# A change to a kernel

A Trainium2 kernel in Tile for eight cores. Each change is traced through the code before it is run; then its result is given, and at the end why.

## The inputs

From the reference program:

~~~python
kernel_name = 'mk_seq_preln_d1_jaxref_r4_cc7249'
~~~

The reference program's inputs, by name, type and shape, before any split over the cores:

~~~text
L0_attn_x: bfloat16 [16, 512, 256]
L0_attn_Wq: bfloat16 [256, 256]
L0_attn_bq: bfloat16 [256]
L0_attn_Wk: bfloat16 [256, 256]
L0_attn_bk: bfloat16 [256]
L0_attn_Wv: bfloat16 [256, 256]
L0_attn_bv: bfloat16 [256]
L0_attn_Wo: bfloat16 [256, 256]
L0_ffn_router_w: bfloat16 [8, 256]
L0_ffn_router_b: bfloat16 [8]
L0_ffn_temperature: bfloat16 [1]
L0_ffn_wg: bfloat16 [8, 256, 512]
L0_ffn_wp: bfloat16 [8, 256, 512]
L0_ffn_wo: bfloat16 [8, 512, 256]
~~~

## The kernel

This version passes the check below. Parts that the changes do not touch are left out, as marked.

~~~python
from concourse import bass, mybir
from concourse.masks import make_identity
from concourse.libnrt import PhysicalAddress, get_dma_mask_from_physical, logical_to_physical_core_id
FP = mybir.dt.float32
BF = mybir.dt.bfloat16
U32 = mybir.dt.uint32
A = mybir.ActivationFunctionType
O = mybir.AluOpType
X = mybir.AxisListType.X
CAP = 168
ROWS = 192
def input_shard_spec():
    return {"L0_attn_x": (("core_a", "core_b", "hbm"), None, None)}
def kernel(tc, ins, outs):
    nc = tc.nc
    v, s, g_, pe = nc.vector, nc.scalar, nc.gpsimd, nc.tensor
    x = ins["L0_attn_x"]
    out = outs[0]
    ALL = [list(range(8))]
    with tc.sbuf_pool(name="const", bufs=1) as cp, tc.sbuf_pool(name="work", bufs=2) as wp_, \
            tc.psum_pool(name="pm", bufs=2) as pm:
        ES = {mybir.EngineType.PE, mybir.EngineType.Activation, mybir.EngineType.DVE}
# ... lines 23 to 26 left out
        xs = cp.tile([128, 8, 256], BF, name="xs")
        wn = {}
        for nm in ("k", "q"):
            wn[nm] = cp.tile([128, 2, 256], BF, name="wn" + nm)
        def ldx(eng, c0, n):
            b = c0 // 4
            eng.dma_start(out=xs[:, c0:c0 + n, :], in_=x[b].rearrange("(c p) e -> p c e", p=128)[:, c0 - 4 * b:c0 - 4 * b + n, :])
        def ldw(eng, t, nm):
            eng.dma_start(out=t[:], in_=ins[nm][:, :].rearrange("(c p) e -> p c e", p=128))
# ... lines 36 to 39 left out
        wv_n = cp.tile([128, 2, 256], BF, name="wvn")
        bqk = cp.tile([4, 2, 4, 32], BF, name="bqk")
        bv = cp.tile([128, 256], BF, name="bv")
        ident = cp.tile([128, 128], BF, name="ident")
        make_identity(nc, ident[:])
        halfc = cp.tile([128, 4], FP, name="halfc")
# ... lines 46 to 50 left out
        warm = cp.tile([128, 4], FP, name="warm")
# ... lines 52 to 54 left out
        wo_n = cp.tile([128, 2, 256], BF, name="won")
        nc.sync.dma_start(out=wo_n[:], in_=ins["L0_attn_Wo"][:, :].rearrange("(c p) e -> p c e", p=128))
        rb = cp.tile([128, 8], BF, name="rb")
        nc.sync.dma_start(out=rb[:], in_=ins["L0_ffn_router_b"][:].partition_broadcast(128))
        tmp = cp.tile([128, 1], BF, name="tmp")
        nc.sync.dma_start(out=tmp[:], in_=ins["L0_ffn_temperature"][:].partition_broadcast(128))
        rw_n = cp.tile([8, 256], BF, name="rwn")
        nc.sync.dma_start(out=rw_n[:], in_=ins["L0_ffn_router_w"][:, :])
        xrT = []
        for b in range(2):
            t = cp.tile([128, 2, 512], BF, name=f"xrT{b}")
            nc.sync.dma_start_transpose(out=t[:], in_=x[b])
            xrT.append(t)
        wg = cp.tile([128, 8, 2, 512], BF, name="wg")
        wpp = cp.tile([128, 8, 2, 512], BF, name="wpp")
        wo = cp.tile([128, 8, 4, 256], BF, name="wo")
# ... lines 71 to 74 left out
        ohs = [[cp.tile([128, 4, 2, ROWS], BF, name=f"oh{b}{k}") for k in range(4)] for b in range(2)]
        hs = [cp.tile([128, 4, ROWS], BF, name=f"h{k}") for k in range(4)]
        ind = cp.tile([128, 4], FP, name="ind")
        sel4 = ident[:].rearrange("p (a b) -> p a b", a=4)
        augq = cp.tile([128, 512], BF, name="augq")
        augk = cp.tile([128, 512], BF, name="augk")
        v.memset(augq[:], 0.0)
        wT = {}
        for nm in ("k", "q"):
            wT[nm] = cp.tile([128, 2, 16, 32], BF, name="wT" + nm)
# ... lines 85 to 93 left out
        bqkf = {nm: cp.tile([128, 4], FP, name=f"bf{nm}") for nm in ("q", "k")}
        identf = cp.tile([128, 128], FP, name="identf")
        ones = cp.tile([128, 128], FP, name="ones")
        onesb = cp.tile([128, 128], BF, name="onesb")
        io8i = cp.tile([128, 8], mybir.dt.int32, name="io8i")
        io8 = cp.tile([128, 8], FP, name="io8")
        base8 = cp.tile([128, 8], FP, name="base8")
        triu = cp.tile([128, 128], BF, name="triu")
        ioci = cp.tile([128, CAP], mybir.dt.int32, name="ioci")
        ioc = cp.tile([128, CAP], BF, name="ioc")
# ... lines 104 to 121 left out
        invT = cp.tile([128, 1], FP, name="invT")
        sumrw = cp.tile([128, 8], FP, name="sumrw")
        rwT = cp.tile([128, 2, 8], BF, name="rwT")
        woT = cp.tile([128, 2, 272], BF, name="woT")
        wvT = cp.tile([128, 2, 256], BF, name="wvT")
        def mm(shape, dt=FP, nm="mm"):
            return pm.tile(list(shape), dt, name=nm, tag="mm")
        def prep_qk(nm, eng):
            pt = mm([128, 2, 256], BF)
            for c in range(2):
                for f in range(2):
                    pe.transpose(pt[:, c, 128 * f:128 * f + 128], wn[nm][:, f, 128 * c:128 * c + 128], ident[:])
            src = pt[:].rearrange("p c (h d) -> p c h d", h=16)
            (s.copy if eng is s else v.tensor_copy)(wT[nm][:, :, :, 0:16], src)
        def prep_v():
            pt = mm([128, 2, 256], BF)
            for c in range(2):
                for f in range(2):
                    pe.transpose(pt[:, c, 128 * f:128 * f + 128], wv_n[:, f, 128 * c:128 * c + 128], ident[:])
            v.tensor_copy(wvT[:], pt[:])
        def prep_o():
            pt = mm([128, 2, 256], BF)
            for c in range(2):
                for f in range(2):
                    pe.transpose(pt[:, c, 128 * f:128 * f + 128], wo_n[:, f, 128 * c:128 * c + 128], ident[:])
            v.tensor_copy(woT[:, :, 0:256], pt[:])
            ptr = mm([128, 2, 8], BF)
            for c in range(2):
                pe.transpose(ptr[:, c, :], rw_n[:, 128 * c:128 * c + 128], ident[0:8, 0:8])
            v.tensor_copy(rwT[:], ptr[:])
        def prep_r():
# ... lines 153 to 158 left out
            mh = wp_.tile([128, 2, 8], FP, name="mh")
# ... lines 160 to 165 left out
        def lnstats(src):
            st = wp_.tile([128, 4, 6], FP, name="st1")
            mv = wp_.tile([128, 4, 2], FP, name="mv1")
            rs = wp_.tile([128, 4], FP, name="rs1")
            for c in range(4):
                v.bn_stats(st[:, c, :], src[:, c, :])
                v.bn_aggr(mv[:, c, :], st[:, c, :])
            g_.tensor_scalar(rs[:], mv[:, :, 1], 1e-5, None, O.add)
            g_.tensor_tensor(rs[:], rs[:], halfc[:], O.pow)
            return mv, rs
        def lnapply(src, dst, mv, rs, eng):
            for c in range(4):
                eng.tensor_scalar(dst[:, c, :], src[:, c, :], mv[:, c, 0:1], rs[:, c:c + 1], O.subtract, O.mult)
        def tr_tok(src, dst, copy):
            pt = mm([128, 2, 512], BF)
            for e in range(2):
                for c in range(4):
                    pe.transpose(pt[:, e, 128 * c:128 * c + 128], src[:, c, 128 * e:128 * e + 128], ident[:])
            copy(dst[:], pt[:])
# ... lines 185 to 187 left out
        for b in range(2):
            qT.append(ap_.tile([128, 4, 512], BF, name=f"qt{b}"))
            kT.append(ap_.tile([128, 4, 512], BF, name=f"kt{b}"))
            va = ap_.tile([128, 4, 16, 32], BF, name=f"va{b}")
            vA.append(va)
            xT1.append(ap_.tile([128, 2, 512], BF, name=f"xT{b}"))
        def ln1(b, eng):
            xn = ap_.tile([128, 4, 256], BF, name="xn", bufs=1)
            src = xs[:, 4 * b:4 * b + 4]
            lnapply(src, xn, *lnstats(src), eng)
            return xn
        def qk(b, gi, nm, cuts=(0, 512), dst=None, xT=None):
            dst = (qT[b] if nm == "q" else kT[b])[:, gi, :] if dst is None else dst[:]
            xT = xT or xT1[b]
            ps = mm([128, 512])
            for c in range(2):
                pe.matmul(ps[:], wT[nm][:, c, 4 * gi:4 * gi + 4, :].rearrange("p a b -> p (a b)"), xT[:, c, :], start=c == 0, stop=c == 1)
            for lo, hi in zip(cuts, cuts[1:]):
                v.scalar_tensor_tensor(dst[:, lo:hi], ps[:, lo:hi], bqkf[nm][:, gi:gi + 1], aug[nm][:, lo:hi], O.add, O.add)
        def vproj(b, t2, dst=None, xT=None):
            dst, xT = dst or vA[b], xT or xT1[b]
            ps = mm([128, 2, 256])
            for t in range(2):
                for c in range(2):
                    pe.matmul(ps[:, t, :], xT[:, c, 128 * (2 * t2 + t):128 * (2 * t2 + t) + 128], wvT[:, c, :], start=c == 0, stop=c == 1)
            v.tensor_tensor(dst[:, 2 * t2:2 * t2 + 2, :, 0:16], ps[:].rearrange("p t (h d) -> p t h d", h=16),
                            bv[:].rearrange("p (h d) -> p h d", h=16).unsqueeze(1).to_broadcast([128, 2, 16, 16]), O.add)
        mine = [cp.tile([128, 1024], BF, name=f"mine{b}") for b in range(2)]
        rcp = cp.tile([128, 2, 4, 2, 8], FP, name="rcp")
        attk = [cp.tile([128, 4, 256], BF, name=f"attk{b}") for b in range(2)]
        def scores(u, pr):
            b, gi, kc = u
            ps = psc.tile([128, 2, 512], FP, name="ps", tag="ps")
            for j in range(2):
                r = 32 * (2 * pr + j)
                pe.matmul(ps[:, j, :], kT[b][r:r + 32, gi, 128 * kc:128 * kc + 128], qT[b][r:r + 32, gi, :],
                          start=True, stop=True, tile_position=(r, 0))
            return ps
        def expo(ps):
            p = ap_.tile([128, 2, 512], BF, name="p", bufs=15)
            s.activation(p[:], ps[:], A.Exp, scale=0.25)
            return p
        po = [None]
# ... lines 231 to 245 left out
        def wt(nm, shape=(128, 4, 8), dt=FP):
            return wp_.tile(list(shape), dt, name=nm)
        def b4(a):
            return a.unsqueeze(2).to_broadcast([128, 4, 8])
        def b8(a):
            return a.unsqueeze(1).to_broadcast([128, 4, 8])
        res = [None, None]
        state = [{}, {}]
        fl = cp.tile([128, 4], FP, name="fl")
        def after(b, tail):
            ev = v.tensor_copy
            def ev2(dst, src):
                s.copy(dst[:, 0], src[:, 0])
                v.tensor_copy(dst[:, 1], src[:, 1])
            st = state[b]
            def keep(key, make):
                if key not in st:
                    st[key] = make()
                return st[key]
            def s_att():
                st["aT"] = wp_.tile([128, 2, 512], BF, name="aT", bufs=1)
                tr_tok(attk[b], st["aT"], ev2 if tail else ev)
                keep("x1", lambda: wp_.tile([128, 4, 256], FP, name="x1"))
                keep("L", lambda: wt("L"))
                keep("st", lambda: wt("st", (128, 4, 6)))
                keep("mv", lambda: wt("mv", (128, 4, 2)))
                keep("rs", lambda: wt("rs", (128, 4)))
                keep("xn", lambda: wp_.tile([128, 4, 256], BF, name="xn2"))
            def s_wo(ts):
                def go():
                    for t in ts:
# ... lines 277 to 279 left out
                        for c in range(2):
                            pe.matmul(ps[:, 256:264], xrT[b][:, c, 128 * t:128 * t + 128], rwT[:, c, :], start=False, stop=c == 1 and not tail)
                        if tail:
                            pe.matmul(ps[:, 0:256], ident[:], xs[:, 4 * b + t, :], start=False, stop=True)
                            s.copy(st["x1"][:, t, :], ps[:, 0:256])
                        else:
                            v.tensor_tensor(st["x1"][:, t, :], ps[:, 0:256], xs[:, 4 * b + t, :], O.add)
                        v.tensor_reduce(st["L"][:, t, :], ps[:, 256:272].rearrange("p (a e) -> p e a", a=2), X, O.add)
                        if tail:
                            v.bn_stats(st["st"][:, t, :], ps[:, 0:256])
                            v.bn_aggr(st["mv"][:, t, :], st["st"][:, t, :])
                    for t in () if tail else ts:
                        v.bn_stats(st["st"][:, t, :], st["x1"][:, t, :])
                        v.bn_aggr(st["mv"][:, t, :], st["st"][:, t, :])
                return go
            def s_ln():
                mv, rs, L = st["mv"], st["rs"], st["L"]
                g_.tensor_scalar(rs[:], mv[:, :, 1], 1e-5, None, O.add)
                g_.tensor_tensor(rs[:], rs[:], halfc[:], O.pow)
                t1 = wt("t1")
                v.tensor_tensor(t1[:], b4(mv[:, :, 0]), b8(sumrw[:]), O.mult)
                v.tensor_tensor(L[:], L[:], t1[:], O.subtract)
                v.tensor_tensor(L[:], L[:], b4(rs[:]), O.mult)
                v.tensor_tensor(L[:], L[:], b8(rb[:]), O.add)
                rm = wt("rm", (128, 4))
                v.tensor_reduce(rm[:], L[:], X, O.max)
                v.tensor_tensor(L[:], L[:], b4(rm[:]), O.subtract)
                lnapply(st["x1"], st["xn"], mv, rs, g_)
                g_.tensor_tensor(st["x1"][:], st["x1"][:], st["xn"][:], O.add)
            def s_c1():
                pt = mm([8, 4, 128])
                for t in range(4):
                    pe.transpose(pt[:, t, :], st["L"][:, t, :], identf[:])
                keep("cm", lambda: wt("cm", (8, 1)))
                v.tensor_reduce(st["cm"][:], pt[:].rearrange("p a b -> p (a b)"), X, O.max)
            def s_c2():
                pcm = mm([128, 8])
                pe.matmul(pcm[:], st["cm"][:].to_broadcast([8, 128]), identf[0:8, 0:8], start=True, stop=True)
                L = st["L"]
                v.tensor_tensor(L[:], L[:], b8(pcm[:]), O.subtract)
                keep("K", lambda: wt("K"))
            def s_c3():
                L = st["L"]
                s.activation(st["K"][:], L[:], A.Exp, scale=invT[:])
                keep("r", lambda: wt("rsk", (128, 4)))
                keep("c", lambda: wt("csk", (128, 8)))
                keep("G", lambda: wt("G"))
                keep("R", lambda: wt("R", dt=BF))
                v.tensor_reduce(st["r"][:], st["K"][:], X, O.add)
                v.reciprocal(st["r"][:], st["r"][:])
                v.tensor_tensor(st["R"][:], st["K"][:], b4(st["r"][:]), O.mult)
            def s_it(it):
                def go():
                    K, r, c, G = st["K"], st["r"], st["c"], st["G"]
                    pc = mm([128, 8])
                    for t in range(4):
                        pe.matmul(pc[:], onesb[:], st["R"][:, t, :], start=t == 0, stop=t == 3)
                    v.reciprocal(c[:], pc[:])
                    v.tensor_tensor(G[:], K[:], b8(c[:]), O.mult)
                    if it < 2:
                        v.tensor_reduce(r[:], G[:], X, O.add)
                        v.reciprocal(r[:], r[:])
                        v.tensor_tensor(st["R"][:], K[:], b4(r[:]), O.mult)
                    else:
                        s_m()
                return go
            def s_m():
                r, G = st["r"], st["G"]
                v.tensor_tensor(G[:], G[:], b4(r[:]), O.mult)
                m8 = keep("m8", lambda: wt("m8"))
                ix = wt("ix", dt=U32)
                for t in range(4):
                    v.max(m8[:, t, :], G[:, t, :])
                for t in range(4):
                    v.max_index(ix[:, t, :], m8[:, t, :], G[:, t, :])
                ixf = wt("ixf", (128, 4, 2))
                v.tensor_copy(ixf[:], ix[:, :, 0:2])
                o1 = keep("o1", lambda: wt("o1"))
                m = keep("m", lambda: wt("m", dt=BF))
                v.tensor_tensor(o1[:], b8(io8[:]), b4(ixf[:, :, 0]), O.is_equal)
                v.tensor_tensor(m[:], b8(io8[:]), b4(ixf[:, :, 1]), O.is_equal)
                v.tensor_tensor(m[:], o1[:], m[:], O.add)
                st["oh"] = ohs[b]
            def s_top():
                m = st["m"]
                pr = mm([128, 4, 8])
                pe.matmul(pr[:], triu[:], m[:], start=True, stop=False)
                for d in range(1, 4):
                    pe.matmul(pr[:, d:4, :], onesb[:], m[:, 0:4 - d, :], start=False, stop=d == 3)
                rk = keep("rk", lambda: wt("rk"))
                v.scalar_tensor_tensor(rk[:], pr[:], 1.0, m[:], O.add, O.mult)
                v.tensor_scalar(rk[:], rk[:], -1.0, None, O.add)
                v.tensor_reduce(fl[:, 1 + b:2 + b], rk[:].rearrange("p a b -> p (a b)"), X, O.max)
                if b:
                    v.tensor_scalar(fl[:, 1:3], fl[:, 1:3], float(CAP), None, O.is_ge)
            def s_gates():
                G, m, m8 = st["G"], st["m"], st["m8"]
                q = wt("q", (128, 4))
                v.tensor_reduce(q[:], G[:], X, O.add)
                v.tensor_scalar(q[:], q[:], 1e-8, 1e-8, O.add, O.mult)
                v.tensor_tensor(q[:], q[:], m8[:, :, 0], O.add)
                v.tensor_tensor(q[:], q[:], m8[:, :, 1], O.add)
                v.reciprocal(q[:], q[:])
                gk = keep("gk", lambda: wt("gk", (128, 4, 2)))
                v.tensor_tensor(gk[:], m8[:, :, 0:2], q[:].unsqueeze(2).to_broadcast([128, 4, 2]), O.mult)
                gw = keep("gw", lambda: wt("gw", dt=BF))
                v.tensor_tensor(G[:], G[:], m[:], O.mult)
                v.tensor_tensor(gw[:], G[:], b4(q[:]), O.mult)
                keep("idx", lambda: wt("idx", (128, 2, 4), U32))
                v.tensor_scalar(keep("ov", lambda: wt("ov"))[:], st["rk"][:], float(CAP), None, O.is_ge)
                res[b] = (st["xn"], st["x1"], gw, st["oh"], st["idx"], gk)
            def rows_ops():
                pos, p1, rows = wt("pos"), wt("p1"), wt("rows", (128, 2, 4))
                rk, m, ov = st["rk"], st["m"], st["ov"]
                return [
                    lambda: v.tensor_tensor(pos[:], rk[:], b8(base8[:]), O.add),
                    lambda: v.scalar_tensor_tensor(pos[:], ov[:], 4096.0, pos[:], O.mult, O.add),
                    lambda: v.tensor_scalar(pos[:], pos[:], 4.0 * ROWS if b else 8.0 * ROWS, None, O.min),
                    lambda: v.tensor_tensor(p1[:], st["o1"][:], pos[:], O.mult),
                    lambda: v.tensor_tensor(pos[:], m[:], pos[:], O.mult),
                    lambda: v.tensor_reduce(rows[:, 0, :], p1[:], X, O.add),
                    lambda: v.tensor_reduce(rows[:, 1, :], pos[:], X, O.add),
                    lambda: v.tensor_tensor(rows[:, 1, :], rows[:, 1, :], rows[:, 0, :], O.subtract),
                    lambda: v.tensor_copy(st["idx"][:], rows[:]),
                ]
            def s_rows():
                for f in rows_ops():
                    f()
            st["rows_ops"] = rows_ops
            def oh_ops(k):
                return [lambda e=e, t=t: v.tensor_scalar(st["oh"][k][:, t, e, 0:CAP], ioc[:], st["rk"][:, t, 2 * k + e:2 * k + e + 1], None, O.is_equal)
                        for e in range(2) for t in range(4)]
            st["oh_ops"] = oh_ops
            def s_oh(k, v=v):
                def go():
                    for e in range(2):
                        for t in range(4):
                            v.tensor_scalar(st["oh"][k][:, t, e, 0:CAP], ioc[:], st["rk"][:, t, 2 * k + e:2 * k + e + 1], None, O.is_equal)
                return go
            wos = [s_wo(range(4))] if tail else [s_wo((0, 1)), s_wo((2, 3))]
            return [s_att] + wos + [s_ln, s_c1] + ([lambda: (s_c2(), s_c3())] if tail else [s_c2, s_c3]) + [s_it(i) for i in range(3)] + [s_top] + ([s_oh(0), s_gates, s_oh(3, g_), s_oh(1), s_oh(2)] if tail else
                    [s_oh(0), s_gates, s_oh(1, g_), s_oh(2, g_), s_oh(3)]) + [s_rows]
        tp_ = ptl = None
        def tm(shape, dt=FP):
            return ptl.tile(list(shape), dt, name="tm", tag="tm") if phase[0] else mm(shape, dt)
        phase = [0]
        def copy(dst, src):
            (s.copy if phase[0] else v.tensor_copy)(dst, src)
        yd = [nc.dram_tensor("yd0", [8 * ROWS + 1, 256], BF), nc.dram_tensor("yd1", [4 * ROWS + 1, 256], BF)]
        zrow = cp.tile([1, 256], BF, name="zrow")
        v.memset(zrow[:], 0.0)
        for b in range(2):
            nc.sync.dma_start(out=yd[b][(8 - 4 * b) * ROWS:(8 - 4 * b) * ROWS + 1, :], in_=zrow[:])
        class Sparse:
            def __init__(self, b):
                self.b = b
                self.xg, self.H, self.PO = {}, {}, {}
                self.xn, self.acc, self.gw, self.oh, self.idx, self.gk = res[b]
                self.ohf = [o[:].rearrange("p t e s -> p t (e s)") for o in self.oh]
            def gather(self, e):
                pgt = tm([128, 2, CAP])
                for d in range(2):
                    for t in range(4):
                        pe.matmul(pgt[:, d, :], self.xn[:, t, 128 * d:128 * d + 128], self.oh[e // 2][:, t, e % 2, 0:CAP], start=t == 0, stop=t == 3)
                xg = cp.tile([128, 2, CAP], BF, name="xg", bufs=6)
                self.xg[e] = xg
                return lambda: copy(xg[:], pgt[:])
            def gates(self):
                self.gs = tp_.tile([128, 12, 2], FP, name="gs")
                self.ohT = tp_.tile([128, 6, 512], BF, name="ohT")
                gsp = mm([128, 12, 2])
                for T in range(6, 12):
                    k = T // 3
                    for t in range(4):
                        pe.matmul(gsp[:, T, :], self.ohf[k][:, t, 128 * (T % 3):128 * (T % 3) + 128], self.gw[:, t, 2 * k:2 * k + 2], start=t == 0, stop=t == 3)
                return lambda: v.tensor_copy(self.gs[:, 6:12, :], gsp[:, 6:12, :])
            def gp(self, e, f2):
                if not f2:
                    self.H[e] = hs[e % 4]
                if not phase[0]:
                    for f in (2 * f2, 2 * f2 + 1):
                        ps = mm([128, 2, CAP])
                        for k, w in enumerate((wg, wpp)):
                            for c in range(2):
                                pe.matmul(ps[:, k, :], w[:, e, c, 128 * f:128 * f + 128], self.xg[e][:, c, :], start=c == 0, stop=c == 1)
                        rg = cp.tile([128, 2, CAP], BF, name="rg", bufs=3)
                        v.tensor_scalar(rg[:, 0, :], ps[:, 0, :], 0.0, None, O.max)
                        v.tensor_tensor(self.H[e][:, f, 0:CAP], ps[:, 1, :], rg[:, 0, :], O.mult)
                    return None
                pg = tm([128, 2, CAP])
                pp = tm([128, 2, CAP])
                for w, dst in ((wg, pg), (wpp, pp)):
                    for f in range(2):
                        for c in range(2):
                            pe.matmul(dst[:, f, :], w[:, e, c, 128 * (2 * f2 + f):128 * (2 * f2 + f) + 128], self.xg[e][:, c, :], start=c == 0, stop=c == 1)
                def ev():
                    rg = cp.tile([128, 2, CAP], BF, name="rg", bufs=3)
                    s.activation(rg[:], pg[:], A.Relu)
                    v.tensor_tensor(self.H[e][:, 2 * f2:2 * f2 + 2, 0:CAP], pp[:], rg[:], O.mult)
                return ev
            def trans(self, ep, half):
                tiles = (3 * ep + 1, 3 * ep + 2) if half else (3 * ep,)
                pT = mm([128, len(tiles), 512], BF)
                for k, T in enumerate(tiles):
                    for t in range(4):
                        pe.transpose(pT[:, k, 128 * t:128 * t + 128], self.ohf[ep][:, t, 128 * (T % 3):128 * (T % 3) + 128], ident[:])
                return lambda: v.tensor_copy(self.ohT[:, tiles[0] - 6:tiles[-1] - 5, :], pT[:])
            def yy(self, ep):
                if not ep:
                    self.Y = (tp_ if self.b else cp).tile([128, 12, 256], BF, name=f"Y{self.b}")
                y0, y1, y2 = tm([128, 256]), tm([128, 256]), tm([128, 256])
                H0, H1 = self.H[2 * ep], self.H[2 * ep + 1]
                for f in range(4):
                    pe.matmul(y0[:], H0[:, f, 0:128], wo[:, 2 * ep, f, :], start=f == 0, stop=f == 3)
                for f in range(4):
                    pe.matmul(y1[0:64, :], H0[:, f, 128:192], wo[:, 2 * ep, f, :], start=f == 0, stop=f == 3, tile_position=(0, 0))
                    pe.matmul(y1[64:128, :], H1[:, f, 0:64], wo[:, 2 * ep + 1, f, :], start=f == 0, stop=f == 3, tile_position=(0, 64))
                for f in range(4):
                    pe.matmul(y2[:], H1[:, f, 64:192], wo[:, 2 * ep + 1, f, :], start=f == 0, stop=f == 3)
                def ev():
                    T, Y = 3 * ep, self.Y
                    if not self.b or ep < 2:
                        for k, y in enumerate((y0, y1, y2)):
                            s.copy(Y[:, T + k, :], y[:])
                        nc.sync.dma_start(out=yd[self.b][128 * T:128 * T + 384, :].rearrange("(k p) d -> p k d", p=128), in_=Y[:, T:T + 3, :])
                        return
                    gs = self.gs
                    s.mul(Y[:, T, :], y0[:], gs[:, T, 0:1])
                    s.mul(Y[0:64, T + 1, :], y1[0:64, :], gs[0:64, T + 1, 0:1])
                    s.mul(Y[64:128, T + 1, :], y1[64:128, :], gs[64:128, T + 1, 1:2])
                    s.mul(Y[:, T + 2, :], y2[:], gs[:, T + 2, 1:2])
                return ev
            def out(self, t):
                return mine[self.b][:, 256 * t:256 * t + 256]
            def comb(self, t, last):
                if not last:
                    self.PO[t] = tm([128, 256])
                po = self.PO[t]
                for T in range(9, 12) if last else range(6, 9):
                    pe.matmul(po[:], self.ohT[:, T - 6, 128 * t:128 * t + 128], self.Y[:, T, :], start=T == 6, stop=T == 11)
                if not last:
                    return None
                return lambda: v.tensor_tensor(self.out(t), po[:], self.acc[:, t, :], O.add)
            def fetch(self):
                self.yg = tp_.tile([128, 2, 4, 256], BF, name="yg", bufs=2)
                for t in range(4):
                    for k in range(2):
                        g_.indirect_dma_start(out=self.yg[:, k, t, :], out_offset=None, in_=yd[self.b][:, :],
                                              in_offset=bass.IndirectOffsetOnAxis(ap=self.idx[:, k, t:t + 1], axis=0))
            def mix(self, t):
                acc, gk = self.acc[:, t, :], self.gk
                v.scalar_tensor_tensor(acc, self.yg[:, 0, t, :], gk[:, t, 0:1], acc, O.mult, O.add)
                v.scalar_tensor_tensor(acc if self.b else self.out(t), self.yg[:, 1, t, :], gk[:, t, 1:2], acc, O.mult, O.add)
        drip = []
        def run(seq, n=1):
            ev = None
            for f in seq:
                nev = f()
                if ev:
                    ev()
                ev = nev
                for _ in range(min(n, len(drip))):
                    drip.pop(0)()
                yield
            if ev:
                ev()
        def pieces_a(S):
            seq = [lambda: S.gather(0), lambda: S.gather(1)]
            for ep in range(4):
                for e in (2 * ep, 2 * ep + 1):
                    seq += [lambda e=e: S.gp(e, 0), lambda e=e: S.gp(e, 1)]
                    if e + 2 < 8:
                        seq.append(lambda e=e: S.gather(e + 2))
                    if e == 2 * ep and ep:
                        seq.append(lambda ep=ep: S.yy(ep - 1))
            return run(seq + [lambda: None, lambda: S.yy(3)])
        def pieces_b(S, Sa):
            seq = [lambda: S.gather(0), lambda: S.gather(1)]
            for ep in range(4):
                for e in (2 * ep, 2 * ep + 1):
                    seq += [lambda e=e: S.gp(e, 0), lambda e=e: S.gp(e, 1)]
                    if e == 2:
                        seq.append(lambda: S.yy(0))
                    if e == 4:
                        seq.append(S.fetch)
                    if e + 2 < 8:
                        seq.append(lambda e=e: S.gather(e + 2))
                    if e in (3, 4):
                        seq += [lambda e=e: Sa.mix(2 * e - 6), lambda e=e: Sa.mix(2 * e - 5)]
                    if e == 3:
                        seq += [S.gates, lambda: S.yy(1)]
                    if ep > 1:
                        seq.append(lambda ep=ep, e=e: S.trans(ep, e % 2))
            part = lambda t, last: lambda: S.comb(t, last)
            mix = lambda t: lambda: S.mix(t)
            seq += [lambda: S.yy(2), mix(0), part(0, 0), mix(1), lambda: S.yy(3), part(1, 0), part(0, 1), part(1, 1), part(2, 0), mix(2), part(2, 1),
                    part(3, 0), mix(3), part(3, 1)]
            return run(seq, 2)
        I32 = mybir.dt.int32
        flags = cp.tile([1, 4], I32, name="flags")
        def range_ops():
            r2 = rcp[:].rearrange("p a b c d -> p (a b c d)")
            return [
                lambda: v.tensor_reduce(fl[:, 0:1], r2, X, O.max),
                lambda: v.tensor_reduce(fl[:, 3:4], r2, X, O.min),
                lambda: v.tensor_scalar(fl[:, 0:1], fl[:, 0:1], 1e30, None, O.is_gt),
                lambda: v.tensor_scalar(fl[:, 3:4], fl[:, 3:4], 1e-30, None, O.is_lt),
                lambda: v.tensor_tensor(fl[:, 0:1], fl[:, 0:1], fl[:, 3:4], O.add),
                lambda: v.memset(fl[:, 3:4], 0.0),
            ]
        def s_flags():
            ps = mm([1, 8])
            pe.matmul(ps[:, 0:4], ones[:, 0:1], fl[:], start=True, stop=True)
            v.tensor_copy(flags[:], ps[:, 0:4])
            v.tensor_tensor(flags[:, 3:4], flags[:, 0:1], flags[:, 1:2], O.max)
            v.tensor_tensor(flags[:, 3:4], flags[:, 3:4], flags[:, 2:3], O.max)
        ALLE = [mybir.EngineType.PE, mybir.EngineType.Activation, mybir.EngineType.DVE, mybir.EngineType.Pool, mybir.EngineType.SP]
        def flag(ap, engines=ALLE):
            return nc.values_load(ap, engines=engines)
        def dense(b, e, fb, xT, gov):
            h = fb.tile([128, 4, 512], BF, name="fh")
            for f in range(4):
# ... lines 602 to 605 left out
                r = fb.tile([128, 512], BF, name="fr")
                s.activation(r[:], pg[:], A.Relu)
                v.tensor_tensor(h[:, f, :], pp[:], r[:], O.mult)
            acc = res[b][1]
            for t in range(4):
                y = tm([128, 256])
                for f in range(4):
                    pe.matmul(y[:], h[:, f, 128 * t:128 * t + 128], wo[:, e, f, :], start=f == 0, stop=f == 3)
                v.scalar_tensor_tensor(acc[:, t, :], y[:], gov[:, t, e:e + 1], acc[:, t, :], O.mult, O.add)
        def mend_overflow(b, fb):
            st = state[b]
            xT = fb.tile([128, 2, 512], BF, name=f"fxT{b}")
            tr_tok(st["xn"], xT, v.tensor_copy)
            gov = fb.tile([128, 4, 8], FP, name=f"fgov{b}")
            v.tensor_tensor(gov[:], st["gw"][:], st["ov"][:], O.mult)
            cnt = fb.tile([1, 8], I32, name=f"fcnt{b}")
            ps = mm([1, 8])
            for t in range(4):
                pe.matmul(ps[:], ones[:, 0:1], st["ov"][:, t, :], start=t == 0, stop=t == 3)
            v.tensor_copy(cnt[:], ps[:])
            for e in range(8):
                with tc.If(flag(cnt[0:1, e:e + 1]) > 0):
                    dense(b, e, fb, xT, gov)
        def mend_softmax(fb):
            q1, k1 = fb.tile([128, 512], BF, name="fq"), fb.tile([128, 512], BF, name="fk")
            va, xT = fb.tile([128, 4, 16, 32], BF, name="fva"), fb.tile([128, 2, 512], BF, name="fxT")
            p, pT = fb.tile([128, 512], BF, name="fp"), fb.tile([128, 4, 128], BF, name="fpT")
            mx, rc, xn = fb.tile([128, 1], FP, name="fmx"), fb.tile([128, 1], FP, name="frc"), fb.tile([128, 4, 256], BF, name="fxn")
            v.memset(va[:, :, :, 16:32], 1.0)
            for b in range(2):
                src = xs[:, 4 * b:4 * b + 4]
                lnapply(src, xn, *lnstats(src), v)
                tr_tok(xn, xT, v.tensor_copy)
                for t2 in range(2):
                    vproj(b, t2, va, xT)
                for gi in range(4):
                    qk(b, gi, "q", dst=q1, xT=xT)
                    qk(b, gi, "k", dst=k1, xT=xT)
                    for i in range(4):
                        h, r = 4 * gi + i, 32 * i
                        for t in range(4):
                            sc = tm([128, 512])
                            pe.matmul(sc[:], q1[r:r + 32, 128 * t:128 * t + 128], k1[r:r + 32, :], start=True, stop=True, tile_position=(r, 0))
                            v.tensor_reduce(mx[:], sc[:], X, O.max)
                            v.tensor_scalar(mx[:], mx[:], -0.25, None, O.mult)
                            s.activation(p[:], sc[:], A.Exp, scale=0.25, bias=mx[:])
                            pt = mm([128, 4, 128], BF)
                            for k in range(4):
                                pe.transpose(pt[:, k, :], p[:, 128 * k:128 * k + 128], ident[:])
                            v.tensor_copy(pT[:], pt[:])
                            o = mm([128, 32])
                            for k in range(4):
                                pe.matmul(o[:], pT[:, k, :], va[:, k, h, :], start=k == 0, stop=k == 3)
                            v.reciprocal(rc[:], o[:, 16:17])
                            v.tensor_scalar(attk[b][:, t, 16 * h:16 * h + 16], o[:, 0:16], rc[:], None, O.mult)
            for b in range(2):
                for f in after(b, True):
                    f()
            for _ in pieces_a(SA[0]):
                pass
            s_flags()
        def mend():
            with tc.sbuf_pool(name="fb", bufs=1) as fb:
                with tc.If(flag(flags[0:1, 0:1]) > 0):
                    mend_softmax(fb)
                for b in range(2):
                    with tc.If(flag(flags[0:1, 1 + b:2 + b]) > 0):
                        mend_overflow(b, fb)
        def prelude():
            xn = ap_.tile([128, 4, 256], BF, name="xn", bufs=1)
            st = wp_.tile([128, 4, 6], FP, name="st0")
            mv = wp_.tile([128, 4, 2], FP, name="mv0")
            rs = wp_.tile([128, 4], FP, name="rs0")
            nb = wp_.tile([128, 4], FP, name="nb0")
# ... lines 680 to 694 left out
            for hf in range(2):
# ... lines 696 to 699 left out
                c += 1
                s.activation(xn[:, c, :], xs[:, c, :], A.Identity, bias=nb[:, c:c + 1], scale=rs[:, c:c + 1])
                for c in (2 * hf, 2 * hf + 1):
                    for e in range(2):
                        pe.transpose(pt[:, e, 128 * c:128 * c + 128], xn[:, c, 128 * e:128 * e + 128], ident[:])
                if not hf:
                    for k, nm in enumerate(("q", "k")):
                        v.tensor_copy(bqkf[nm][:], pb[:, k, :])
            v.tensor_copy(xT1[0][:, 0, :], pt[:, 0, :])
            s.copy(xT1[0][:, 1, :], pt[:, 1, :])
            prep_v()
            qk(0, 0, "q")
# ... lines 712 to 716 left out
        def at(n, f):
            bg.setdefault(n, []).append(f)
        xnb = []
        jobs = [lambda: qk(0, 1, "q"), lambda: qk(0, 1, "k"), lambda: vproj(0, 0), lambda: vproj(0, 1),
# ... lines 721 to 724 left out
        slot = [0, 1, 2, 3, 4, 5, 6, 7, 8, 9, 10, 10, 11, 12, 13, 14, 15, 18, 21, 22, 24]
        for n, f in zip(slot, jobs):
            at(n, f)
        at(1, lambda: xnb.append(ln1(1, g_)))
        SA = []
        stages = after(0, False)
        mid = {25: stages.pop(6)}
        bg.setdefault(24, []).insert(0, stages.pop(5))
        for n, f in zip((18, 19, 20, 21, 23, 25, 26, 27, 28, 28, 29, 28, 28), stages):
            at(n, f)
        pa = []
        def start_a():
            SA.append(Sparse(0))
            pa.append(pieces_a(SA[0]))
        at(29, start_a)
        for n in range(30, 32):
# ... lines 741 to 744 left out
        pts = {}
        for n, u in enumerate(units):
            ps = [expo(pend[0])]
            mid.get(n, lambda: None)()
            ps.append(expo(pend[1]))
            pts.setdefault(n // 4, []).append(ps)
            if n + 1 < len(units):
                pend = [scores(units[n + 1], 0), scores(units[n + 1], 1)]
            if n >= 4:
                m, q = n // 4 - 1, n % 4
                for q in ((2 * q, 2 * q + 1) if q < 2 else ()) if m == 3 else (q,):
                    pv(m, q, pts[m])
            for f in bg.get(n, []):
# ... lines 758 to 765 left out
        def send_all():
            with tc.collective(replica_groups=ALL, shared_outs=[e[:] for e in every], sems=8) as cc:
                for arm in tc.SwitchCoreId([mybir.EngineType.Pool, mybir.EngineType.SP], n=256):
# ... lines 769 to 774 left out
                    if me:
                        for k in range(8):
                            cc.remote_dma(every[k][:, me - 1, :], quarter(k), remote_sem=cc.sems[k],
                                          pid=to.pnc, routing_id=to.rid, dma_engine_mask=masks[me])
                    else:
                        cc.wait_entry_barrier(synchronizes=[])
                        to_out = out.rearrange("(r b) (t p) d -> b t p r d", b=2, p=128)
# ... lines 782 to 785 left out
                            nc.sync.dma_start(out=to_out[k // 4, k % 4, :, 1:], in_=every[k][:])
        ev_cm = tc.sbuf_pool(name="ev", bufs=1, reuse_waits="tile")
        ev_ = ev_cm.__enter__()
        every = [ev_.tile([128, 7, 256], BF, name=f"every{k}") for k in range(8)]
        gen = pa[0]
        next(gen)
        chain = after(1, True)
        chain.insert(10, s_flags)
        chain, rest = chain[:-4], chain[-4:]
        for i, (f, k) in enumerate(zip(chain, (2, 1, 5, 2, 2, 2, 2, 4, 2, 1, 0, 1))):
            f()
            if i == 1:
                stages[-2]()
                drip += range_ops()
                drip += state[0]["rows_ops"]()
            for _ in range(k):
                next(gen, None)
        for _ in gen:
            pass
        rest[0]()
        assert not drip
        def finish():
            nonlocal tp_
            drip.extend(state[1]["oh_ops"](1) + state[1]["oh_ops"](2) + state[1]["rows_ops"]())
            with tc.sbuf_pool(name="tail", bufs=1, reuse_waits="tile") as tp_:
                SA[0].fetch()
                for _ in pieces_b(Sparse(1), SA[0]):
                    pass
        with tc.If(flag(flags[0:1, 3:4]) > 0, preferred_fallthrough_block=False) as cmp:
            mend()
            finish()
        with cmp.Else():
            finish()
        ordered.__exit__(None, None, None)
        send_all()
        pt_cm.__exit__(None, None, None)
        ev_cm.__exit__(None, None, None)
~~~

## The check

Each version is built for the chip and then run in the instruction-level simulator with its race detector on. The run must end, and the outputs must be finite and agree with the reference within bounds. A version can fail by a data race, a semaphore race, a deadlock, NaN or inf, wrong values, a read of memory that it has not written, or a refusal by the build. The simulator fills memory that was never written with NaN and refuses most reads of bytes that still belong to an earlier tile. Tile gives a tile its slot at its first write; tiles of one tag take their slots in the order in which the code first writes them, while other ready work may be reordered; a deadlock over slots is found when the kernel is built.

## Change 1, to the kernel above

~~~diff
--- before.py
+++ after.py
@@ -372,22 +372,29 @@
                 v.tensor_reduce(fl[:, 1 + b:2 + b], rk[:].rearrange("p a b -> p (a b)"), X, O.max)
                 if b:
                     v.tensor_scalar(fl[:, 1:3], fl[:, 1:3], float(CAP), None, O.is_ge)
+            def gates_ops():
+                G, m, m8 = st["G"], st["m"], st["m8"]
+                q, gm = wt("q", (128, 4)), wt("gm")
+                gk = keep("gk", lambda: wt("gk", (128, 4, 2)))
+                gw = keep("gw", lambda: wt("gw", dt=BF))
+                keep("idx", lambda: wt("idx", (128, 2, 4), U32))
+                ov = keep("ov", lambda: wt("ov"))
+                res[b] = (st["xn"], st["x1"], gw, st["oh"], st["idx"], gk)
+                return [
+                    lambda: v.tensor_reduce(q[:], G[:], X, O.add),
+                    lambda: v.tensor_tensor(gm[:], G[:], m[:], O.mult),
+                    lambda: v.tensor_scalar(q[:], q[:], 1e-8, 1e-8, O.add, O.mult),
+                    lambda: v.tensor_scalar(ov[:], st["rk"][:], float(CAP), None, O.is_ge),
+                    lambda: v.tensor_tensor(q[:], q[:], m8[:, :, 0], O.add),
+                    lambda: v.tensor_tensor(q[:], q[:], m8[:, :, 1], O.add),
+                    lambda: v.reciprocal(q[:], q[:]),
+                    lambda: v.tensor_tensor(gk[:], m8[:, :, 0:2], q[:].unsqueeze(2).to_broadcast([128, 4, 2]), O.mult),
+                    lambda: v.tensor_tensor(gw[:], gm[:], b4(q[:]), O.mult),
+                ]
             def s_gates():
-                G, m, m8 = st["G"], st["m"], st["m8"]
-                q = wt("q", (128, 4))
-                v.tensor_reduce(q[:], G[:], X, O.add)
-                v.tensor_scalar(q[:], q[:], 1e-8, 1e-8, O.add, O.mult)
-                v.tensor_tensor(q[:], q[:], m8[:, :, 0], O.add)
-                v.tensor_tensor(q[:], q[:], m8[:, :, 1], O.add)
-                v.reciprocal(q[:], q[:])
-                gk = keep("gk", lambda: wt("gk", (128, 4, 2)))
-                v.tensor_tensor(gk[:], m8[:, :, 0:2], q[:].unsqueeze(2).to_broadcast([128, 4, 2]), O.mult)
-                gw = keep("gw", lambda: wt("gw", dt=BF))
-                v.tensor_tensor(G[:], G[:], m[:], O.mult)
-                v.tensor_tensor(gw[:], G[:], b4(q[:]), O.mult)
-                keep("idx", lambda: wt("idx", (128, 2, 4), U32))
-                v.tensor_scalar(keep("ov", lambda: wt("ov"))[:], st["rk"][:], float(CAP), None, O.is_ge)
-                res[b] = (st["xn"], st["x1"], gw, st["oh"], st["idx"], gk)
+                for f in gates_ops():
+                    f()
+            st["gates_ops"] = gates_ops
             def rows_ops():
                 pos, p1, rows = wt("pos"), wt("p1"), wt("rows", (128, 2, 4))
                 rk, m, ov = st["rk"], st["m"], st["ov"]
@@ -444,15 +451,12 @@
                 xg = cp.tile([128, 2, CAP], BF, name="xg", bufs=6)
                 self.xg[e] = xg
                 return lambda: copy(xg[:], pgt[:])
-            def gates(self):
-                self.gs = tp_.tile([128, 12, 2], FP, name="gs")
-                self.ohT = tp_.tile([128, 6, 512], BF, name="ohT")
-                gsp = mm([128, 12, 2])
-                for T in range(6, 12):
-                    k = T // 3
-                    for t in range(4):
-                        pe.matmul(gsp[:, T, :], self.ohf[k][:, t, 128 * (T % 3):128 * (T % 3) + 128], self.gw[:, t, 2 * k:2 * k + 2], start=t == 0, stop=t == 3)
-                return lambda: v.tensor_copy(self.gs[:, 6:12, :], gsp[:, 6:12, :])
+            def weigh(self):
+                self.ohg = [tp_.tile([128, 4, 2, ROWS], BF, name=f"ohg{k}") for k in (2, 3)]
+                self.ohT = tp_.tile([128, 4, 6, 128], BF, name="ohT")
+                for t in range(4):
+                    for k in (2, 3):
+                        g_.tensor_tensor(self.ohg[k - 2][:, t], self.oh[k][:, t], self.gw[:, t, 2 * k:2 * k + 2].unsqueeze(2).to_broadcast([128, 2, ROWS]), O.mult)
             def gp(self, e, f2):
                 if not f2:
                     self.H[e] = hs[e % 4]
@@ -477,13 +481,11 @@
                     s.activation(rg[:], pg[:], A.Relu)
                     v.tensor_tensor(self.H[e][:, 2 * f2:2 * f2 + 2, 0:CAP], pp[:], rg[:], O.mult)
                 return ev
-            def trans(self, ep, half):
-                tiles = (3 * ep + 1, 3 * ep + 2) if half else (3 * ep,)
-                pT = mm([128, len(tiles), 512], BF)
-                for k, T in enumerate(tiles):
-                    for t in range(4):
-                        pe.transpose(pT[:, k, 128 * t:128 * t + 128], self.ohf[ep][:, t, 128 * (T % 3):128 * (T % 3) + 128], ident[:])
-                return lambda: v.tensor_copy(self.ohT[:, tiles[0] - 6:tiles[-1] - 5, :], pT[:])
+            def trans(self, t):
+                pT = mm([128, 6, 128], BF)
+                for T in range(6):
+                    pe.transpose(pT[:, T, :], self.ohg[T // 3][:, t].rearrange("p e s -> p (e s)")[:, 128 * (T % 3):128 * (T % 3) + 128], ident[:])
+                return lambda: s.copy(self.ohT[:, t], pT[:])
             def yy(self, ep):
                 if not ep:
                     self.Y = (tp_ if self.b else cp).tile([128, 12, 256], BF, name=f"Y{self.b}")
@@ -498,16 +500,10 @@
                     pe.matmul(y2[:], H1[:, f, 64:192], wo[:, 2 * ep + 1, f, :], start=f == 0, stop=f == 3)
                 def ev():
                     T, Y = 3 * ep, self.Y
+                    for k, y in enumerate((y0, y1, y2)):
+                        s.copy(Y[:, T + k, :], y[:])
                     if not self.b or ep < 2:
-                        for k, y in enumerate((y0, y1, y2)):
-                            s.copy(Y[:, T + k, :], y[:])
                         nc.sync.dma_start(out=yd[self.b][128 * T:128 * T + 384, :].rearrange("(k p) d -> p k d", p=128), in_=Y[:, T:T + 3, :])
-                        return
-                    gs = self.gs
-                    s.mul(Y[:, T, :], y0[:], gs[:, T, 0:1])
-                    s.mul(Y[0:64, T + 1, :], y1[0:64, :], gs[0:64, T + 1, 0:1])
-                    s.mul(Y[64:128, T + 1, :], y1[64:128, :], gs[64:128, T + 1, 1:2])
-                    s.mul(Y[:, T + 2, :], y2[:], gs[:, T + 2, 1:2])
                 return ev
             def out(self, t):
                 return mine[self.b][:, 256 * t:256 * t + 256]
@@ -516,7 +512,7 @@
                     self.PO[t] = tm([128, 256])
                 po = self.PO[t]
                 for T in range(9, 12) if last else range(6, 9):
-                    pe.matmul(po[:], self.ohT[:, T - 6, 128 * t:128 * t + 128], self.Y[:, T, :], start=T == 6, stop=T == 11)
+                    pe.matmul(po[:], self.ohT[:, t, T - 6, :], self.Y[:, T, :], start=T == 6, stop=T == 11)
                 if not last:
                     return None
                 return lambda: v.tensor_tensor(self.out(t), po[:], self.acc[:, t, :], O.add)
@@ -554,6 +550,9 @@
                         seq.append(lambda ep=ep: S.yy(ep - 1))
             return run(seq + [lambda: None, lambda: S.yy(3)])
         def pieces_b(S, Sa):
+            part = lambda t, last: lambda: S.comb(t, last)
+            mix = lambda t: lambda: S.mix(t)
+            tr = lambda t: lambda: S.trans(t)
             seq = [lambda: S.gather(0), lambda: S.gather(1)]
             for ep in range(4):
                 for e in (2 * ep, 2 * ep + 1):
@@ -567,13 +566,11 @@
                     if e in (3, 4):
                         seq += [lambda e=e: Sa.mix(2 * e - 6), lambda e=e: Sa.mix(2 * e - 5)]
                     if e == 3:
-                        seq += [S.gates, lambda: S.yy(1)]
-                    if ep > 1:
-                        seq.append(lambda ep=ep, e=e: S.trans(ep, e % 2))
-            part = lambda t, last: lambda: S.comb(t, last)
-            mix = lambda t: lambda: S.mix(t)
-            seq += [lambda: S.yy(2), mix(0), part(0, 0), mix(1), lambda: S.yy(3), part(1, 0), part(0, 1), part(1, 1), part(2, 0), mix(2), part(2, 1),
-                    part(3, 0), mix(3), part(3, 1)]
+                        seq.append(lambda: S.yy(1))
+                    if e == 6:
+                        seq.append(tr(0))
+            seq += [mix(0), lambda: S.yy(2), mix(1), lambda: S.yy(3), tr(1), part(0, 0), part(0, 1), tr(2), mix(2), part(1, 0), part(1, 1), tr(3), mix(3), part(2, 0), part(2, 1),
+                    part(3, 0), part(3, 1)]
             return run(seq, 2)
         I32 = mybir.dt.int32
         flags = cp.tile([1, 4], I32, name="flags")
@@ -792,7 +789,8 @@
         chain = after(1, True)
         chain.insert(10, s_flags)
         chain, rest = chain[:-4], chain[-4:]
-        for i, (f, k) in enumerate(zip(chain, (2, 1, 5, 2, 2, 2, 2, 4, 2, 1, 0, 1))):
+        chain[-1] = lambda: drip.extend(state[1]["gates_ops"]())
+        for i, (f, k) in enumerate(zip(chain, (2, 1, 5, 2, 2, 2, 2, 4, 2, 1, 0, 0))):
             f()
             if i == 1:
                 stages[-2]()
@@ -803,13 +801,16 @@
         for _ in gen:
             pass
         rest[0]()
-        assert not drip
+        while drip:
+            drip.pop(0)()
         def finish():
             nonlocal tp_
             drip.extend(state[1]["oh_ops"](1) + state[1]["oh_ops"](2) + state[1]["rows_ops"]())
             with tc.sbuf_pool(name="tail", bufs=1, reuse_waits="tile") as tp_:
                 SA[0].fetch()
-                for _ in pieces_b(Sparse(1), SA[0]):
+                S = Sparse(1)
+                S.weigh()
+                for _ in pieces_b(S, SA[0]):
                     pass
         with tc.If(flag(flags[0:1, 3:4]) > 0, preferred_fallthrough_block=False) as cmp:
             mend()
~~~

### Trace

1. The diff, hunk by hunk.
 - `gates_ops` replaces the body of `s_gates`. It makes `q`, a new `gm` (tag "gm", 128 B per partition, two buffers), and `gk`, `gw`, `idx`, `ov`. It sets `res[b]` at once and returns nine deferred VectorE operations.
 - `Sparse.gates` (PSUM `gsp`, SBUF `gs`) is removed. `weigh` is new: two `ohg` tiles [128,4,2,192] BF, `ohT` reshaped to [128,4,6,128], and eight GpSimd multiplies of `self.oh[k]` by `gw`.
 - `trans` now works per token block t: one PSUM tile [128,6,128] BF and a ScalarE copy.
 - `yy` evacuates without gate scaling, and `comb` indexes `ohT[:, t, T - 6, :]`.
 - `pieces_b` gets a new order for `tr`, `mix`, `yy` and `part`.
 - The driver puts the gates of b=1 on `drip`, changes the last count from 1 to 0, and drains `drip` in place of the assert.
 - `finish` calls `S.weigh()` before `pieces_b`.

2. Which chain entry is replaced? `after(1, True)` gives att 0, wo 1, ln 2, c1 3, c2+c3 4, it 5 to 7, top 8, oh(0) 9, gates 10, oh(3) 11, oh(1) 12, oh(2) 13, rows 14. After `chain.insert(10, s_flags)` the gates are entry 11. `chain[:-4]` keeps entries 0 to 11, so `chain[-1]` is the gates, and `rest` is oh(3), oh(1), oh(2), rows. The replacement hits the right entry.

3. Do the gates of b=1 finish before their readers? `for _ in gen` drips some, and `while drip: drip.pop(0)()` issues the remainder before `finish` or `mend`. So `gw` and `ov` are written before `Sparse(1)`, `weigh` and `mend_overflow`. The operations keep their dependences: `q` is reduced, scaled, added to twice and inverted before `gk` and `gw` use it, and `gm` precedes `gw`. `G` is no longer masked in place, and no later printed line needs the masked `G`.

4. For b=0 the gates run at slot 29, and `start_a` is appended to slot 29 after them, so `res[0]` is set. `range_ops` and `rows_ops` of state 0 number 15; the counts from i=1 to i=10 sum to 1+5+2+2+2+2+4+2+1+0 = 21. The six range operations therefore still precede `s_flags`.

5. `weigh`, operands. `self.oh[k][:, t]` is [128,2,192] BF in SBUF. `gw[:, t, 2*k:2*k+2].unsqueeze(2)` is broadcast to [128,2,192], also SBUF. No operand is in PSUM, which the Trainium skill's GPSIMD reference forbids to that engine. The shapes agree.

6. `weigh`, contents: who writes `oh[2]` and `oh[3]` of b=1 before this read? `res[1]` carries `st["oh"] = ohs[1]`. `ohs[1][3]` comes from `rest[0]()`, the `s_oh(3, g_)` entry, issued before `finish`. `ohs[1][0]` comes from chain entry 9. In the printed lines outside `mend`, `ohs[1][2]` has two possible writers: `rest[2]`, which is never called, and `oh_ops(2)`.

7. `finish` begins with `drip.extend(state[1]["oh_ops"](1) + state[1]["oh_ops"](2) + ...)`. That only queues lambdas: entries 0 to 7 are k=1, 8 to 15 are k=2, 16 to 24 are rows. The sole popper after this is `run`, inside the iteration of `pieces_b`. `SA[0].fetch()` and `Sparse(1)` pop nothing. Then `S.weigh()` executes with all 25 entries still queued.

8. First trip of `weigh`: t=0, k=2 reads `ohs[1][2][:, 0]`, columns 0 to 191 of both experts. Its columns 0 to 167 are written by drip entries 8 and 12, popped in steps 5 and 7 of `pieces_b`. Middle trip, t=2, k=2: entries 10 and 14, also later. Last trip, t=3, k=3: `ohs[1][3]`, written. Four of the eight multiplies therefore precede their producers in the code.

9. Could scheduling rescue this? Dependences are recorded in traced order. The multiply reads first and `oh_ops(2)` writes afterwards, so the edge makes the write wait for the read. The old code had no such problem: `gates` and `trans` were entries after e=3, when at least 18 steps with two pops each had emptied the 25 entries.

10. What lies in the bytes? `ohs[1][2]` is a `const` tile. Every printed write to the one-hots covers `0:CAP`. The transposes use all 192 columns per expert, so padding columns 168 to 191 must be set in left-out lines; whether that fill also covers 0 to 167 is not shown. If it covers only the padding, columns 0 to 167 were never written and the multiply reads NaN fill. If it covers the whole tile, the weights of experts 4 and 5 for b=1 become zero and the outputs are finite but wrong. The `mend` path could fill the tile through `after(1, True)`, but it runs only on a raised flag, and the `Else` arm has no such writer.

11. Does the damage reach the output? `trans(t)` transposes `ohg[0]` for T=0 to 2 into `ohT`, and `comb(t, 0)` multiplies it with `Y[:, 6:9]` into `po`, which is added into `mine[1]`. All four token blocks are affected.

12. The remaining order of `pieces_b`. `gather(2)` is step 5, after eight pops, just enough for `oh_ops(1)`. `gather(4)` is step 12, after 22 pops. `fetch` is step 21, after all 25. `tr(0)` evacuates long before `part(0, 0)`; `tr(1)`'s copy is issued after `part(0, 0)`, before `part(1, 0)`; `tr(2)` and `tr(3)` likewise evacuate during `mix(2)` and `mix(3)`. `yy(3)`'s copies follow `tr(1)`, before `part(0, 1)`. Each `mix(t)` precedes `part(t, 1)`. These close.

13. `trans` needs 6·128·2 = 1536 B, within one 2 KiB bank. The ScalarE copy reads BF from PSUM, which the Trainium skill's PSUM page allows for any dtype. The transpose outputs are unit-step with even lengths, so its pairing warning is met.

14. Space: the tail pool gains 2·3072 B of `ohg` and loses 96 B of `gs`; `ohT` stays at 6144 B. The total cannot be formed from the printed lines, so a refusal for space remains a small possibility.

15. Weighing. The fault met on every schedule in the ordinary arm is `weigh` reading `ohs[1][2]` before `oh_ops(2)` writes it. The build has no evident objection, and ordering edges exist, so a race is not expected. Since the printed writers restrict themselves to `0:CAP`, a padding-only fill is the likelier hidden line, and the forecast is a read of never-written memory; NaN as the reported symptom comes next, then wrong values if the whole tile was zeroed.

Verdict before the run: it reads memory that it has not written, or goes out of bounds (chance of passing: 3 in 100).

### Result

The version read memory that it had not written, or went out of bounds.

~~~text
concourse.bass_interp.WorkerFailure: Worker process crashed during simulation: 1 (exit code 1), 2 (exit code 1), 3 (exit code 1), 4 (exit code 1), 5 (exit code 1), 6 (exit code 1), 7 (exit code 1), 8 (exit code 1)
Worker 1 raised RuntimeError: Attempt to read data for sbuf tensor oh12_177 (id: 30) accessed memory that's partially uninitialized
(The other workers' errors are in this exception's `raised`, and on stderr.)
~~~

## Trying a fix

Steps 7 and 8 found it: `oh12_177`, the tensor in worker 1's line, is `ohs[1][2]`, read by `weigh` while `oh_ops(2)` is still queued. "Partially uninitialized" fits columns 0 to 167 unwritten. `weigh` must follow pop 16 and precede `tr(0)`; the old place of `gates` does both.

~~~diff
--- before.py
+++ after.py
@@ -567,5 +567,5 @@
                         seq += [lambda e=e: Sa.mix(2 * e - 6), lambda e=e: Sa.mix(2 * e - 5)]
                     if e == 3:
-                        seq.append(lambda: S.yy(1))
+                        seq += [S.weigh, lambda: S.yy(1)]
                     if e == 6:
                         seq.append(tr(0))
@@ -810,5 +810,4 @@
                 SA[0].fetch()
                 S = Sparse(1)
-                S.weigh()
                 for _ in pieces_b(S, SA[0]):
                     pass
~~~

`weigh` becomes step 18 of `pieces_b`; 34 pops have been offered before it, so all 25 queued operations are issued. `tr(0)` at e=6 still follows. The step allocates no PSUM tile and returns nothing to evacuate, and the build already accepted the space. The later `fetch` moves one step back, still after the row indices. What remains is a fault the early crash hid in the new order of `tr` and `comb`, or in left-out lines. Chance of passing: 90 in 100.

The patched version passed the check.

The pass confirms the new place of `S.weigh` in the simulator; the patched version was not run on a chip. The patch cures the fault and keeps the change, giving up only the start of the multiplies ahead of `pieces_b`. Any entry after `gather(3)` and before `tr(0)` would also put them behind `oh_ops(2)`. The two hunks were run together, so neither is proven alone.

## Why change 1 failed

The deciding rule is that Tile records dependences in the order in which the code issues the operations, so a write traced after a read waits for that read and cannot supply it.

The kernel before change 1 first read this tile in `gather(4)`, at entry 12, and the pops of the first eight entries had already issued `oh_ops(2)`. Its `S.gates` stood at entry 18.

A chip would multiply leftover bytes into the weights of experts 4 and 5, so it would be harmed (not run).

The trace in hindsight. The forecast was right, by the right cause. Steps 7 and 8 decided it, and they hold.

Step 9 is false in its count: "at least 18 steps with two pops each". Before entry 18, `S.gates`, there are 17 steps, and 13 suffice.

Step 10 left open what the left-out fill covers. The message settles that it does not cover the whole tile. The pass of the patched version, whose `weigh` reads all 192 columns, settles that left-out lines write the padding. Space (step 14) is settled for the simulator: the patched version builds with the same tiles. Step 12's order after `e == 3` is also borne out by that pass in the simulator.

To carry over. When an operand's producers sit in a queue of deferred lambdas, count the pops before each newly placed reader; a call moved ahead of the loop that drains the queue is traced before its producers.
